# A change to a kernel

A Trainium2 kernel in Tile for eight cores. Each change is traced through the code before it is run; then its result is given, and at the end why.

## The inputs

From the reference program:

~~~python
kernel_name = 'mk_adaln_d1_jaxref_r4_0504c2'
~~~

The reference program's inputs, by name, type and shape, before any split over the cores:

~~~text
L0_attn_x: bfloat16 [2, 2048, 256]
L0_attn_w_attn: bfloat16 [256, 2056]
L0_attn_w_proj: bfloat16 [1024, 256]
L0_attn_ln_w: bfloat16 [64]
L0_ffn_Wr: bfloat16 [8, 256]
L0_ffn_W1: bfloat16 [8, 256, 1024]
L0_ffn_b1: bfloat16 [8, 1024]
L0_ffn_W2: bfloat16 [8, 1024, 256]
L0_ffn_b2: bfloat16 [8, 256]
L0_ffn_fw1: bfloat16 [256, 1024]
L0_ffn_fb1: bfloat16 [1024]
L0_ffn_fw2: bfloat16 [1024, 256]
L0_ffn_fb2: bfloat16 [256]
L0_c: bfloat16 [2, 256]
L0_wmod: bfloat16 [256, 1536]
~~~

## The kernel

This version passes the check below. Parts that the changes do not touch are left out, as marked.

~~~python
import math
import numpy as np
import concourse.bass as bass
from concourse import mybir
from concourse.act_sets import SETS
from concourse.kernels.custom_comms.operand import DstId, remote_transfer
from concourse.libnrt import PhysicalAddress, get_dma_mask_from_physical, logical_to_physical_core_id
F32 = mybir.dt.float32
BF16 = mybir.dt.bfloat16
U32 = mybir.dt.uint32
ALU = mybir.AluOpType
ACTF = mybir.ActivationFunctionType
AX = mybir.AxisListType
T = 2048
D = 256
NC4 = 4
E = 8
I = 1024
SLOT = 64
BIG = 1000.0
def input_shard_spec():
    return {"L0_attn_x": ("core_a", None, None), "L0_c": ("core_a", None)}
def _bf16(a):
    import ml_dtypes
    return np.asarray(a, dtype=np.float32).astype(ml_dtypes.bfloat16)
def _rope_tables():
    d = 64
    div = (2.0 * np.pi / float(T) ** (np.arange(0, d, 2, dtype=np.float32) / d)).astype(np.float32)
    ang = np.arange(T, dtype=np.float32)[:, None] * div[None, :]
    sin = np.repeat(np.sin(ang), 2, axis=-1).astype(np.float32)
    cos = np.repeat(np.cos(ang), 2, axis=-1).astype(np.float32)
    sgn = np.where(np.arange(d) % 2 == 0, -1.0, 1.0)
    cosT = np.concatenate([cos.T, cos.T], 0)
    sinT = np.concatenate([(sin * sgn).T, (sin * sgn).T], 0)
    return cosT, sinT
def _mean_free_basis():
    n = 64
    u = np.zeros((n, n))
    for k in range(1, n):
        u[k] = math.sqrt(2.0 / n) * np.cos(math.pi * (np.arange(n) + 0.5) * k / n)
    return u
NARMS = 512
LN_EXP_SET = next(i for i, s in enumerate(SETS) if s.name == "natural_log_exp_and_others")
# ... lines 44 to 56 left out
def kernel(tc, ins, outs):
# ... lines 58 to 62 left out
    c_in, wmod = ins["L0_c"], ins["L0_wmod"]
# ... lines 64 to 67 left out
    cos_d = nc.inline_tensor(_bf16(cosT), name="cosT")
    sin_d = nc.inline_tensor(_bf16(sinT), name="sinT")
    U = _mean_free_basis()
# ... lines 71 to 73 left out
    ub_d = nc.inline_tensor(_bf16(ublk), name="ublk")
# ... lines 75 to 83 left out
    cf = np.concatenate([np.eye(128), tri, np.ones((128, 128)), np.tile(np.arange(64.0), (128, 1)), np.tile(BIG + np.arange(64.0), (128, 1))], 1).astype(np.float32)
    smalls = np.concatenate([sqs, np.full((128, 1), 1e-5), np.full((128, 1), math.e), np.full((128, 1), -0.5)], 1).astype(np.float32)
    sm_d = nc.inline_tensor(smalls, name="smalls")
    cf_d = nc.inline_tensor(cf, name="cf32")
    NCF = cf.shape[1]
    from contextlib import ExitStack
    with ExitStack() as st:
        const = st.enter_context(tc.tile_pool(name="const", bufs=1))
        wk = st.enter_context(tc.tile_pool(name="wk", bufs=2))
        sm = st.enter_context(tc.tile_pool(name="sm", bufs=4))
        pS = st.enter_context(tc.tile_pool(name="pS", bufs=4, space=bass.MemoryType.PSUM))
        pacc = st.enter_context(tc.tile_pool(name="pacc", bufs=2, space=bass.MemoryType.PSUM))
        pm_ = st.enter_context(tc.tile_pool(name="pm", bufs=2, space=bass.MemoryType.PSUM))
        att = ExitStack()
        apool = att.enter_context(tc.tile_pool(name="apool", bufs=5))
        ap1 = att.enter_context(tc.tile_pool(name="ap1", bufs=1))
        def sbank():
            return pS.tile([128, 512], F32, name="sb", tag="sb")
        def yacc(cols=512):
            return pacc.tile([128, cols], F32, name="yacc", tag="yacc")
        def acc(cols=512, dt=F32):
            return pm_.tile([128, cols], dt, name="acc", tag="acc")
        nc.scalar.add_instruction(mybir.InstLoadActFuncSet(act_func_set_id=LN_EXP_SET, name=nc.get_next_instruction_name(), ins=[], outs=[]))
        cfs = const.tile([128, NCF], F32, name="cfs")
        smc = const.tile([128, 4], F32, name="smc")
        cbs = const.tile([128, 256], BF16, name="cbs")
        identb = const.tile([128, 128], BF16, name="identb_s")
        ubs = const.tile([128, 128], BF16, name="ubs")
        cT = const.tile([128, 2], BF16, name="cT")
        wmod_s = ap1.tile([128, 2, 1536], BF16, name="wmod_s")
        xs = ap1.tile([128, 16, D], BF16, name="xs")
        wqk = ap1.tile([128, 2, 6, 64], BF16, name="wqk")
        wsw = ap1.tile([128, 2, 6, 64], BF16, name="wsw")
        wv0 = ap1.tile([128, 2, 128], BF16, name="wv0")
        wv = ap1.tile([128, 2, 130], BF16, name="wv")
        coss = ap1.tile([128, T], BF16, name="coss")
        sins = ap1.tile([128, T], BF16, name="sins")
        wp0 = ap1.tile([128, 4, 2, D], BF16, name="wp0")
        wpp = const.tile([128, 8, D], BF16, name="wpp")
        lnw = const.tile([128, 1], F32, name="lnw")
        lnwb = const.tile([128, 1], BF16, name="lnwb")
        xown = const.tile([128, 4, D], BF16, name="xown")
        wr0 = const.tile([8, D], BF16, name="wr0")
        b2s = const.tile([8, D], BF16, name="b2s")
        b1b = const.tile([64, 128], BF16, name="b1b")
        b1s = const.tile([128, E, 8], F32, name="b1s")
        w1s = const.tile([128, E, 2, I], BF16, name="w1s")
        w2s = const.tile([128, E, 8, D], BF16, name="w2s")
        xr = x[0].rearrange("(n p) d -> p n d", p=128)
        wmr = wmod.rearrange("(k p) n -> p k n", p=128)
        war = w_attn.rearrange("(k p) n -> p k n", p=128)
        nc.sync.dma_start(out=xs[:, 0:4, :], in_=xr[:, 0:4, :])
        nc.scalar.dma_start(out=cT[:], in_=c_in[0].rearrange("(k p) -> p k", p=128))
        nc.scalar.dma_start(out=wmod_s[:, :, 0:512], in_=wmr[:, :, 0:512])
        nc.scalar.dma_start(out=ubs[:], in_=ub_d[:, :])
        nc.sync.dma_start(out=smc[:], in_=sm_d[:, :])
        nc.sync.dma_start(out=identb[:], in_=ident_d[:, :])
        nc.sync.dma_start(out=wqk[:, :, 4:6, :].rearrange("p k h d -> p k (h d)"), in_=war[:, :, bass.ds(j * 128 + 1024, 128)])
        for kt in range(2):
            for a in range(2):
                nc.sync.dma_start(out=wqk[:, kt, 2 * a:2 * a + 2, :],
                                  in_=war[:, kt, bass.ds(j * 256, 256)].rearrange("p (v a d) -> p a v d", v=2, a=2)[:, a])
        nc.sync.dma_start(out=wv0[:], in_=war[:, :, bass.ds(j * 128 + 1536, 128)])
        nc.sync.dma_start(out=wv[:, :, 128:130], in_=war[:, :, bass.ds(j * 2 + 2048, 2)])
        nc.sync.dma_start(out=coss[:, 0:1024], in_=cos_d[:, 0:1024])
        nc.sync.dma_start(out=sins[:, 0:1024], in_=sin_d[:, 0:1024])
        nc.sync.dma_start(out=xs[:, 4:8, :], in_=xr[:, 4:8, :])
        nc.sync.dma_start(out=cfs[:], in_=cf_d[:, :])
        nc.sync.dma_start(out=cbs[:], in_=cb_d[:, :])
        nc.sync.dma_start(out=wmod_s[:, :, 512:1536], in_=wmr[:, :, 512:1536])
        nc.sync.dma_start(out=xs[:, 8:12, :], in_=xr[:, 8:12, :])
        nc.sync.dma_start(out=coss[:, 1024:2048], in_=cos_d[:, 1024:2048])
        nc.sync.dma_start(out=sins[:, 1024:2048], in_=sin_d[:, 1024:2048])
        nc.sync.dma_start(out=xs[:, 12:16, :], in_=xr[:, 12:16, :])
        for s in range(2):
            nc.sync.dma_start(out=lnwb[64 * s:64 * s + 64, :], in_=ln_w.rearrange("(p o) -> p o", o=1))
        for s in range(4):
            src = w_proj[s * 256:s * 256 + 256, :].rearrange("(v q d) n -> v d q n", v=2, q=2)
            for v in range(2):
                nc.sync.dma_start(out=wp0[64 * v:64 * v + 64, s, :, :], in_=src[v])
        xown_r = x[0].rearrange("(c q) d -> q c d", q=512)
        nc.sync.dma_start(out=xown[:], in_=xown_r[bass.ds(j * 128, 128), :, :])
        nc.sync.dma_start(out=wr0[:], in_=Wr[:, :])
        nc.sync.dma_start(out=b2s[:], in_=b2[:, :])
        nc.sync.dma_start(out=b1b[:], in_=b1.rearrange("e (m p) -> (e m) p", p=128))
        for e in range(E):
            nc.sync.dma_start(out=w1s[:, e, :, :], in_=W1[e].rearrange("(k p) n -> p k n", p=128))
            nc.sync.dma_start(out=w2s[:, e, :, :], in_=W2[e].rearrange("(m p) n -> p m n", p=128))
        ident_f = cfs[:, 0:128]
        tri_f = cfs[:, 128:256]
        ones_f = cfs[:, 256:384]
# ... lines 175 to 182 left out
        sg = const.tile([128, 2], F32, name="sg")
        sil = const.tile([128, 2], BF16, name="sil")
        silb = ap1.tile([128, 2, 128], BF16, name="silb")
# ... lines 186 to 190 left out
        modc = const.tile([128, 8], F32, name="modc")
        gates = const.tile([128, 2, D], F32, name="gates")
        def mod_half(hf):
            pm = acc(4)
            for i in range(4):
                m = 6 * hf + i
                for kt in range(2):
                    nc.tensor.matmul(pm[:, i:i + 1], lhsT=wmod_s[:, kt, m * 128:(m + 1) * 128], rhs=sil[:, kt:kt + 1],
                                     start=(kt == 0), stop=(kt == 1))
            nc.vector.tensor_copy(modc[:, 4 * hf:4 * hf + 2], pm[:, 0:2])
            nc.vector.tensor_scalar_add(modc[:, 4 * hf + 2:4 * hf + 4], pm[:, 2:4], 1.0)
        def gate_rows():
            for i, m in enumerate((2, 5)):
                pg = acc(D)
                for kt in range(2):
                    nc.tensor.matmul(pg[:], lhsT=silb[:, kt, :], rhs=wmod_s[:, kt, m * D:(m + 1) * D],
                                     start=(kt == 0), stop=(kt == 1))
                yield
                sgn = wk.tile([128, D], F32, name="sgn")
                gv = gates[:, i, :]
                nc.vector.tensor_copy(gv, pg[:])
                nc.vector.tensor_scalar(sgn[:], gv, 0.0, 2.0, ALU.is_ge, ALU.mult)
                nc.vector.scalar_tensor_tensor(gv, gv, -1.0, gv, ALU.mult, ALU.max)
                nc.vector.tensor_scalar_max(gv, gv, 0.25)
                nc.vector.scalar_tensor_tensor(gv, sgn[:], -1.0, gv, ALU.add, ALU.mult)
                load["D"] += 1500
                yield
        wvT = ap1.tile([128, 256], BF16, name="wvT")
        def qkv_weights():
            nc.gpsimd.tensor_copy(wsw[:, :, :, 0::2], wqk[:, :, :, 1::2])
            nc.gpsimd.tensor_copy(wsw[:, :, :, 1::2], wqk[:, :, :, 0::2])
            pt = acc(256, BF16)
            for kt in range(2):
                nc.tensor.transpose(pt[:, kt * 128:kt * 128 + 128], wv0[:, kt, :], identb[:])
            nc.vector.tensor_copy(wvT[:], pt[:])
            pv = acc(256)
            for kt in range(2):
                nc.tensor.matmul(pv[:, kt * 128:kt * 128 + 128], lhsT=wvT[:, kt * 128:kt * 128 + 128], rhs=ubs[:], start=True, stop=True)
            nc.vector.tensor_copy(wv[:, :, 0:128], pv[:].rearrange("p (k n) -> p k n", k=2))
        hT = ap1.tile([128, 2, T], BF16, name="hT")
        qT = ap1.tile([128, 3, T], BF16, name="qT")
        vs = ap1.tile([128, 16, 2, 64], BF16, name="vs")
        run = const.tile([128, 2], F32, name="run")
        nc.vector.memset(run[:], 0.0)
        load = {"A": 0.0, "D": 0.0, "P": 0.0}
        def ln_qkv(c):
            yield
            mv = sm.tile([128, 4, 2], F32, name="mv")
            bs = sm.tile([128, 4, 6], F32, name="bs")
# ... lines 240 to 246 left out
            rs = sm.tile([128, 4], F32, name="rs")
            nc.scalar.activation(rs[:], mv[:, :, 1], ACTF.Ln, bias=eps5)
            nc.scalar.activation(rs[:], rs[:], ACTF.Exp, scale=-0.5)
            load["A"] += 300
            yield
            yield
            xn = wk.tile([128, 4, D], BF16, name="xn")
# ... lines 254 to 256 left out
            yield
            pt = acc(1024, BF16)
            for kt in range(2):
                for i in range(4):
                    nc.tensor.transpose(pt[:, kt * 512 + i * 128:kt * 512 + i * 128 + 128], xn[:, i, kt * 128:kt * 128 + 128], identb[:])
            yield
            for kt in range(2):
                nc.scalar.activation(hT[:, kt, c * 512:c * 512 + 512], pt[:, kt * 512:kt * 512 + 512], ACTF.Identity,
                                     bias=modc[:, kt:kt + 1], scale=modc[:, 2 + kt:3 + kt])
                load["A"] += 664
            yield
            cs = slice(c * 512, c * 512 + 512)
            pz = acc(8)
            pzr = pz[:].rearrange("p (i n) -> p i n", i=4)
            for i in range(4):
                for kt in range(2):
                    lh = hT[:, kt, c * 512 + i * 128:c * 512 + i * 128 + 128]
                    nc.tensor.matmul(pzr[:, i, :], lhsT=lh, rhs=wv[:, kt, 128:130], start=(kt == 0), stop=(kt == 1))
            yield
            z = sm.tile([128, 4, 2], F32, name="z")
            az = sm.tile([128, 4, 2], F32, name="az")
            lg = sm.tile([128, 8, 2], F32, name="lg")
            nc.vector.tensor_scalar_add(z[:], pzr[:, :, :], 6.906768)
            nc.vector.scalar_tensor_tensor(az[:], z[:], -1.0, z[:], ALU.mult, ALU.max)
            yield
            late = []
            for m in (2, 0, 1):
                pq = [acc(), acc()]
                for w_i, w in ((1, wsw), (0, wqk)):
                    for kt in range(2):
                        nc.tensor.matmul(pq[w_i][:], lhsT=w[:, kt, 2 * m:2 * m + 2, :].rearrange("p h d -> p (h d)"),
                                         rhs=hT[:, kt, cs], start=(kt == 0), stop=(kt == 1))
                yield
                if m == 2:
                    nc.scalar.activation(az[:], az[:], ACTF.Exp, scale=-1.0)
                    nc.scalar.activation(az[:], az[:], ACTF.Ln, bias=1.0)
                    load["A"] += 200
                t2 = wk.tile([128, 512], BF16, name="t2")
                m1 = wk.tile([128, 512], BF16, name="m1")
                nc.scalar.copy(t2[:], pq[1][:])
                nc.vector.tensor_mul(m1[:], pq[0][:], coss[:, cs])
                nc.gpsimd.tensor_mul(t2[:], t2[:], sins[:, cs])
                load["A"] += 478
                load["D"] += 602 + 335
                load["P"] += 1107
                for m_, m1_, t2_ in late:
                    nc.vector.tensor_add(qT[:, m_, cs], m1_[:], t2_[:])
                late = [(m, m1, t2)]
                if m == 0:
                    nc.vector.scalar_tensor_tensor(lg[:, 0:4, :], z[:], 0.0, az[:], ALU.min, ALU.subtract)
                    nc.vector.tensor_copy(lg[:, 4, :], run[:])
                    for i in range(3):
                        nc.vector.tensor_add(lg[:, 5 + i, :], lg[:, 4 + i, :], lg[:, i, :])
                    nc.vector.tensor_add(run[:], lg[:, 7, :], lg[:, 3, :])
                    load["D"] += 450
                yield
            pv, pG = acc(), acc(8)
            pvr = pv[:].rearrange("p (i n) -> p i n", i=4)
            nc.tensor.matmul(pG[:], lhsT=tri_f, rhs=lg[:, 0:4, :].rearrange("p a b -> p (a b)"), start=True, stop=False)
            nc.tensor.matmul(pG[:], lhsT=ones_f, rhs=lg[:, 4:8, :].rearrange("p a b -> p (a b)"), start=False, stop=True)
            for i in range(4):
                for kt in range(2):
                    lh = hT[:, kt, c * 512 + i * 128:c * 512 + i * 128 + 128]
                    nc.tensor.matmul(pvr[:, i, :], lhsT=lh, rhs=wv[:, kt, 0:128], start=(kt == 0), stop=(kt == 1))
            yield
            wdec = sm.tile([128, 4, 2], F32, name="wdec")
            nc.scalar.activation(wdec[:].rearrange("p a b -> p (a b)"), pG[:], ACTF.Exp, scale=-1.0)
            load["A"] += 100
            for m_, m1_, t2_ in late:
                nc.vector.tensor_add(qT[:, m_, cs], m1_[:], t2_[:])
            for i in range(4):
                nc.vector.tensor_mul(vs[:, 4 * c + i, :, :], pvr[:, i, :].rearrange("p (v d) -> p v d", v=2),
                                     wdec[:, i, :].unsqueeze(2).broadcast_to([128, 2, 64]))
            nc.vector.tensor_copy(vs[:, 4 * c:4 * c + 4, :, 0], wdec[:])
            load["D"] += 900
            yield
        yrecv = [const.tile([128, 4, 2, 128], BF16, name=f"yrecv{c}") for c in range(4)]
        sq_n = [0]
        ysends = {}
        def s_mm(c, p, si):
            off = max(0, si - 4 * c) * 128
            pss = [sbank(), sbank()]
            for h in range(2):
                hp = slice(64 * h, 64 * h + 64)
                nc.tensor.matmul(pss[h][:, off:], lhsT=qT[hp, 2, si * 128:si * 128 + 128],
                                 rhs=qT[hp, p, c * 512 + off:c * 512 + 512], start=True, stop=True)
            return c, p, si, off, pss, apool.tile([128, 2, 512], BF16, name="at", bufs=8)
        def squares(unit):
            c, p, si, off, pss, at = unit
            f = (512 - off) / 512
            for h in range(2):
# ... lines 348 to 353 left out
                else:
                    s0 = apool.tile([128, 512], BF16, name="s0", bufs=4)
# ... lines 356 to 367 left out
        acs, sent, step_no = {}, {}, [0]
        def av(unit):
            c, p, si, off, _, at = unit
            first, last = si == 4 * c, si == (4 * c - 1 if c else 3)
            if first:
                acs[c, p] = yacc()
            for h in range(2):
                nc.tensor.matmul(acs[c, p][64 * h:64 * h + 64, off:], lhsT=vs[:, si, h, :], rhs=at[:, h, off:],
                                 start=first, stop=last, skip_group_check=True)
            return last
        def norm(cc, c, p):
            yield
            if p == 0:
                ysends[c] = apool.tile([128, 4, 2, 128], BF16, name="ysend", bufs=2)
            ysend, ac = ysends[c], acs[c, p]
            sq = wk.tile([128, 512], BF16, name="sq")
            nc.scalar.activation(sq[:], ac[:], ACTF.Square, scale=sqscale)
            load["A"] += 571
            yield
            pV = acc()
            nc.tensor.matmul(pV[:], lhsT=ohead_b, rhs=sq[:], start=True, stop=True)
            yield
            r = wk.tile([128, 512], F32, name="r")
            nc.scalar.activation(r[:], pV[:], ACTF.Ln)
            nc.scalar.activation(r[:], r[:], ACTF.Exp, scale=-0.5)
            load["A"] += 998
            yield
            yield
            nc.vector.tensor_mul(ysend[:, 0:4, p, :], ac[:].rearrange("p (s t) -> p s t", s=4), r[:].rearrange("p (s t) -> p s t", s=4))
            load["D"] += 602
            yield
            if p == 1:
                yield
                exchange(cc, c)
                sent[c] = step_no[0]
                yield
        def exchange(cc, c):
            ysend, recv = ysends[c], cc.sems[c]
            for arm in tc.SwitchCoreId([mybir.EngineType.Pool], n=NARMS):
                cc.remote_dma_fused([
                    remote_transfer(
                        dst_ids=[DstId(rid=pa.rid, pnc=pa.pnc)], dma_engine_mask=mask, remote_sem=recv.sem,
                        src=ysend[:, t % 4, :, :], dst=yrecv[c][:, arm.logical % 4, :, :])
                    for t, pa, mask in group_writes(arm)
                ])
            cc.wait_inc(recv, 16, acquire=[yrecv[c][:]])
        def proj_weights():
            yield
            nc.vector.tensor_copy(lnw[:], lnwb[:])
            ul = ap1.tile([128, 128], BF16, name="ul")
            nc.vector.tensor_scalar_mul(ul[:], ubs[:], lnw[:])
            yield
            for sp in range(0, 8, 2):
                pws = [acc(D), acc(D)]
                for i in range(2):
                    nc.tensor.matmul(pws[i][:], lhsT=ul[:], rhs=wp0[:, sp // 2, i, :], start=True, stop=True)
                yield
                for i in range(2):
                    nc.vector.tensor_mul(wpp[:, sp + i, :], pws[i][:], gates[:, 0, :])
                load["D"] += 670
                yield
        wrT = const.tile([128, 2, 8], F32, name="wrT")
        b2g = const.tile([8, D], BF16, name="b2g")
        def router_weights():
            pr, pb = acc(16, BF16), acc(64, BF16)
            for kt in range(2):
                nc.tensor.transpose(pr[:, kt * 8:kt * 8 + 8], wr0[:, kt * 128:kt * 128 + 128], identb[0:8, 0:8])
            nc.tensor.transpose(pb[:], b1b[:], identb[0:64, 0:64])
            yield
            nc.vector.tensor_copy(wrT[:].rearrange("p a b -> p (a b)"), pr[:])
            nc.vector.tensor_mul(b2g[:], b2s[:], gates[0:8, 1, :])
            nc.vector.tensor_copy(b1s[:].rearrange("p a b -> p (a b)"), pb[:])
            yield
        x1 = const.tile([128, 4, D], F32, name="x1")
        xg = const.tile([128, 2, E, 4, SLOT], BF16, name="xg")
        selw = const.tile([128, 4, E, SLOT], BF16, name="selw")
        wtT = const.tile([8, 4, 128], BF16, name="wtT")
        def token_tile(c):
            pp = acc(D)
            for sp in range(8):
                nc.tensor.matmul(pp[:], lhsT=yrecv[c][:, sp // 2, sp % 2, :], rhs=wpp[:, sp, :], start=(sp == 0), stop=(sp == 7))
            yield
            nc.vector.tensor_add(x1[:, c, :], pp[:], xown[:, c, :])
            bs = sm.tile([128, 6], F32, name="bs2")
            mv = sm.tile([128, 2], F32, name="mv2")
            nc.vector.bn_stats(bs[:], x1[:, c, :])
            nc.vector.bn_aggr(mv[:], bs[:])
            rs = sm.tile([128, 1], F32, name="rs2")
# ... lines 456 to 469 left out
            xnf = wk.tile([128, D], F32, name="xnf")
            xnb = wk.tile([128, D], BF16, name="xnb")
# ... lines 472 to 479 left out
            h2T = wk.tile([128, 2, 128], F32, name="h2T")
# ... lines 481 to 488 left out
            lgt = sm.tile([128, 8], F32, name="lgt")
            nc.vector.tensor_copy(lgt[:], pl[:])
            top = sm.tile([128, 8], F32, name="top")
            idx = sm.tile([128, 8], U32, name="idx")
            nc.vector.max(top[:], lgt[:])
            nc.vector.max_index(idx[:], top[:], lgt[:])
            w12 = sm.tile([128, 2], F32, name="w12")
            ex = sm.tile([128, 1], F32, name="ex")
# ... lines 497 to 501 left out
            oh = sm.tile([128, 2, 8], F32, name="oh")
            nc.vector.tensor_tensor(oh[:], iota64[:, 0:8].unsqueeze(1).broadcast_to([128, 2, 8]),
                                    idx[:, 0:2].unsqueeze(2).broadcast_to([128, 2, 8]), ALU.is_equal)
            match = sm.tile([128, 8], BF16, name="match")
# ... lines 506 to 511 left out
            slot = sm.tile([128, 8], F32, name="slot")
            nc.vector.scalar_tensor_tensor(slot[:], match[:], BIG, pos[:], ALU.mult, ALU.add)
            sel = wk.tile([128, E, SLOT], BF16, name="sel")
# ... lines 515 to 519 left out
            ohw = sm.tile([128, 2, 8], F32, name="ohw")
            nc.vector.tensor_mul(ohw[:], oh[:], w12[:].unsqueeze(2).broadcast_to([128, 2, 8]))
            wtb = sm.tile([128, 8], BF16, name="wtb")
# ... lines 523 to 532 left out
            for kt in range(2):
                src = pgx[kt][:].rearrange("p (e s) -> p e s", e=E)
                if kt:
                    nc.scalar.activation(xg[:, kt, :, c, :], src, ACTF.Identity, bias=modc[:, 4 + kt:5 + kt], scale=modc[:, 6 + kt:7 + kt])
                else:
                    nc.vector.tensor_scalar(xg[:, kt, :, c, :], src, modc[:, 6 + kt:7 + kt], modc[:, 4 + kt:5 + kt], ALU.mult, ALU.add)
            nc.vector.tensor_mul(selw[:, c, :, :], sel[:], wtb[:].unsqueeze(2).broadcast_to([128, E, SLOT]))
            load["D"] += 1500
            load["A"] += 664
            yield
        def sel_transposes(ct):
            for eh in range(2):
                pst = sbank()
                for e in range(4 * eh, 4 * eh + 4):
                    for tau in range(2):
                        nc.tensor.matmul(pst[64 * tau:64 * tau + 64, e % 4 * 128:e % 4 * 128 + 128], lhsT=selw[:, 2 * ct + tau, e, :], rhs=identb[:],
                                         start=True, stop=True)
                nc.vector.tensor_copy(swT[:, ct, 4 * eh:4 * eh + 4, :].rearrange("p e t -> p (e t)"), pst[:])
        def expert1(e, ct):
            phs = [sbank(), sbank()]
            for hm in range(2):
                for m in range(4):
                    for kt in range(2):
                        nc.tensor.matmul(phs[hm][:, m * 128:m * 128 + 128], lhsT=w1s[:, e, kt, (4 * hm + m) * 128:(4 * hm + m) * 128 + 128],
                                         rhs=xg[:, kt, e, 2 * ct:2 * ct + 2, :].rearrange("p i s -> p (i s)"), start=(kt == 0), stop=(kt == 1))
            return phs
        def gelus(e, ct, phs):
            hb = moe.tile([128, 4, 128], F32, name="hb", bufs=3)
            nc.vector.tensor_add(hb[:], phs[0][:].rearrange("p (m s) -> p m s", m=4),
                                 b1s[:, e, 0:4].unsqueeze(2).broadcast_to([128, 4, 128]))
            nc.scalar.activation(gT[:, e, 0:4, ct * 128:ct * 128 + 128], hb[:], ACTF.Gelu)
            for m in range(4, 8):
                nc.scalar.activation(gT[:, e, m, ct * 128:ct * 128 + 128], phs[1][:, m * 128 - 512:m * 128 - 384], ACTF.Gelu, bias=b1s[:, e, m:m + 1])
        def expert2(e, ct):
            py = yacc(D)
            for m in range(8):
                nc.tensor.matmul(py[:], lhsT=gT[:, e, m, ct * 128:ct * 128 + 128], rhs=w2s[:, e, m, :], start=(m == 0), stop=(m == 7))
            return py
        def combine_start(ct):
            pcs = [acc(D) for _ in range(2)]
            for tau in range(2):
                nc.tensor.matmul(pcs[tau][:], lhsT=wtT[:, 2 * ct + tau, :], rhs=b2g[:], start=True, stop=False)
            return pcs
        def combine_add(ct, e, pcs):
            for tau in range(2):
                hp = slice(64 * tau, 64 * tau + 64)
                nc.tensor.matmul(pcs[tau][:], lhsT=swT[hp, ct, e, :], rhs=Y[hp, e, ct, :], start=False, stop=(e == E - 1))
        def combine_end(ct, pcs):
            for tau in range(2):
                nc.vector.tensor_add(obuf[:, 2 * ct + tau, :], pcs[tau][:], x1[:, 2 * ct + tau, :])
        def send_out(ct):
            with tc.collective(replica_groups=group, shared_outs=[every[ct][:]], sems=1) as cc:
                (recv,) = cc.sems
                inc = cc.remote_dma_broadcast_einops(every[ct][:], obuf[:, 2 * ct:2 * ct + 2, :], remote_sem=recv, repeat="R p c d -> S p R c d")
                cc.wait_inc(recv, inc, acquire=[every[ct][:]])
            for b in range(2):
                for k in range(2):
                    t0 = 512 * (2 * ct + k)
                    nc.sync.dma_start(out=out[b, t0:t0 + 512, :].rearrange("(j p) d -> p j d", p=128), in_=every[ct][:, 4 * b:4 * b + 4, k, :])
        def pump(g):
            return next(g, 0) is None and (next(g, 0) is None)
        def drain(*gens):
            gens = list(gens)
            while gens:
                gens = [g for g in gens if pump(g)]
        ET = mybir.EngineType
        order = {ET.PE, ET.Activation, ET.DVE, ET.Pool}
        with tc.manual_schedule(engines=order):
            g0, g1 = ln_qkv(0), ln_qkv(1)
            for _ in range(3):
                pump(g0)
            mod_half(0)
            qkv_weights()
            pump(g0)
            pump(g1)
            while pump(g0):
                pump(g1)
            drain(g1)
            mod_half(1)
        with tc.collective(replica_groups=group, shared_outs=[y[:] for y in yrecv], sems=4, alternate_barrier_sems=True) as cc:
            with tc.manual_schedule(engines=order):
                lnq = {2: ln_qkv(2), 3: ln_qkv(3)}
                bg = [(None, lnq[2]), (None, gate_rows()), (None, proj_weights()), (None, router_weights()), (None, lnq[3]),
                      (0, token_tile(0)), (1, token_tile(1)), (2, token_tile(2))]
                units = [(c, p, si) for c in range(NC4) for p in range(2) for si in list(range(4 * c, 4 * c + 4)) + list(range(4 * c))]
                pending, norms, active = [], [], []
                def ready(item):
                    return item[0] is None or (item[0] in sent and step_no[0] >= sent[item[0]] + 4)
                for g in range(0, len(units), 2):
                    step_no[0] += 1
                    c = units[g][0]
                    while lnq.get(c) in active:
                        if not pump(lnq[c]):
                            active.remove(lnq[c])
                    cur = [s_mm(*u) for u in units[g:g + 2]]
                    pending.append(cur)
                    fresh = []
                    if len(pending) > 2:
                        for u in pending.pop(0):
                            if av(u):
                                fresh.append(norm(cc, u[0], u[1]))
                    while len(active) < 2 and bg and ready(bg[0]):
                        active.append(bg.pop(0)[1])
                    now = norms + active
                    live = [w for w in now if next(w, 0) is None]
                    for u in cur:
                        squares(u)
                    live = [w for w in live if next(w, 0) is None]
                    norms = [w for w in norms if w not in now or w in live] + fresh
                    active = [w for w in active if w in live]
                for cur in pending:
                    for u in cur:
                        if av(u):
                            norms.append(norm(cc, u[0], u[1]))
                drain(*norms)
                drain(*active)
                for item in bg:
                    drain(item[1])
        att.close()
        moe = st.enter_context(tc.tile_pool(name="moe", bufs=1, reuse_waits="tile"))
        swT = moe.tile([128, 2, E, 128], BF16, name="swT")
        gT = moe.tile([128, E, 8, 256], BF16, name="gT")
        Y = moe.tile([128, E, 2, D], BF16, name="Y")
        obuf = moe.tile([128, 4, D], BF16, name="obuf")
        every = moe.tile([128, 8, 2, D], BF16, name="every0"), moe.tile([128, 8, 2, D], BF16, name="every1")
        with tc.manual_schedule(engines=order):
            tt3 = token_tile(3)
            todo = [(ct, e) for ct in range(2) for e in range(E)]
            pcs = None
            sel_transposes(0)
            for n in range(len(todo) + 1):
                if n < len(todo):
                    ct, e = todo[n]
                    if n == E:
                        drain(tt3)
                        sel_transposes(1)
                    phs = expert1(e, ct)
                if n:
                    ct2, e2 = todo[n - 1]
                    py = expert2(e2, ct2)
                if n < len(todo):
                    gelus(e, ct, phs)
                if n:
                    nc.vector.tensor_mul(Y[:, e2, ct2, :], py[:], gates[:, 1, :])
                    if ct2 == 0 and e2 == E - 1:
                        pcs = combine_start(0)
                        for e_ in range(E):
                            combine_add(0, e_, pcs)
                        combine_end(0, pcs)
                        send_out(0)
                        pcs = combine_start(1)
                    elif ct2 == 1 and e2:
                        combine_add(1, e2 - 1, pcs)
                if 2 <= n < E:
                    pump(tt3)
                    pump(tt3)
            combine_add(1, E - 1, pcs)
            combine_end(1, pcs)
            send_out(1)
~~~

## The check

Each version is built for the chip and then run in the instruction-level simulator with its race detector on. The run must end, and the outputs must be finite and agree with the reference within bounds. A version can fail by a data race, a semaphore race, a deadlock, NaN or inf, wrong values, a read of memory that it has not written, or a refusal by the build. The simulator fills memory that was never written with NaN and refuses most reads of bytes that still belong to an earlier tile. Tile gives a tile its slot at its first write; tiles of one tag take their slots in the order in which the code first writes them, while other ready work may be reordered; a deadlock over slots is found when the kernel is built.

## Change 1, to the kernel above

~~~diff
--- before.py
+++ after.py
@@ -106,14 +106,18 @@
         nc.scalar.add_instruction(mybir.InstLoadActFuncSet(act_func_set_id=LN_EXP_SET, name=nc.get_next_instruction_name(), ins=[], outs=[]))
         cfs = const.tile([128, NCF], F32, name="cfs")
         smc = const.tile([128, 4], F32, name="smc")
+        smg = const.tile([128, 1], F32, name="smg")
         cbs = const.tile([128, 256], BF16, name="cbs")
         identb = const.tile([128, 128], BF16, name="identb_s")
         ubs = const.tile([128, 128], BF16, name="ubs")
         cT = const.tile([128, 2], BF16, name="cT")
         wmod_s = ap1.tile([128, 2, 1536], BF16, name="wmod_s")
         xs = ap1.tile([128, 16, D], BF16, name="xs")
-        wqk = ap1.tile([128, 2, 6, 64], BF16, name="wqk")
-        wsw = ap1.tile([128, 2, 6, 64], BF16, name="wsw")
+        wq = ap1.tile([128, 2, 2, 2, 64], BF16, name="wq")
+        wk0 = ap1.tile([128, 2, 128], BF16, name="wk0")
+        wqs = ap1.tile([128, 2, 2, 128], BF16, name="wqs")
+        wks = ap1.tile([128, 2, 128], BF16, name="wks")
+        wqp = ap1.tile([128, 2, 2, 128], BF16, name="wqp")
         wv0 = ap1.tile([128, 2, 128], BF16, name="wv0")
         wv = ap1.tile([128, 2, 130], BF16, name="wv")
         coss = ap1.tile([128, T], BF16, name="coss")
@@ -133,28 +137,28 @@
         wmr = wmod.rearrange("(k p) n -> p k n", p=128)
         war = w_attn.rearrange("(k p) n -> p k n", p=128)
         nc.sync.dma_start(out=xs[:, 0:4, :], in_=xr[:, 0:4, :])
-        nc.scalar.dma_start(out=cT[:], in_=c_in[0].rearrange("(k p) -> p k", p=128))
-        nc.scalar.dma_start(out=wmod_s[:, :, 0:512], in_=wmr[:, :, 0:512])
-        nc.scalar.dma_start(out=ubs[:], in_=ub_d[:, :])
         nc.sync.dma_start(out=smc[:], in_=sm_d[:, :])
+        nc.sync.dma_start(out=cT[:], in_=c_in[0].rearrange("(k p) -> p k", p=128))
         nc.sync.dma_start(out=identb[:], in_=ident_d[:, :])
-        nc.sync.dma_start(out=wqk[:, :, 4:6, :].rearrange("p k h d -> p k (h d)"), in_=war[:, :, bass.ds(j * 128 + 1024, 128)])
-        for kt in range(2):
-            for a in range(2):
-                nc.sync.dma_start(out=wqk[:, kt, 2 * a:2 * a + 2, :],
-                                  in_=war[:, kt, bass.ds(j * 256, 256)].rearrange("p (v a d) -> p a v d", v=2, a=2)[:, a])
-        nc.sync.dma_start(out=wv0[:], in_=war[:, :, bass.ds(j * 128 + 1536, 128)])
-        nc.sync.dma_start(out=wv[:, :, 128:130], in_=war[:, :, bass.ds(j * 2 + 2048, 2)])
-        nc.sync.dma_start(out=coss[:, 0:1024], in_=cos_d[:, 0:1024])
-        nc.sync.dma_start(out=sins[:, 0:1024], in_=sin_d[:, 0:1024])
+        nc.sync.dma_start(out=wmod_s[:, :, 0:512], in_=wmr[:, :, 0:512])
+        ja = nc.scalar.partition_id() % 4
+        nc.scalar.dma_start(out=wk0[:], in_=war[:, :, bass.ds(ja * 128 + 1024, 128)])
+        nc.scalar.dma_start(out=wq[:].rearrange("p k v a d -> p k (v a d)"), in_=war[:, :, bass.ds(ja * 256, 256)])
+        nc.scalar.dma_start(out=wv[:, :, 128:130], in_=war[:, :, bass.ds(ja * 2 + 2048, 2)])
+        nc.scalar.dma_start(out=wv0[:], in_=war[:, :, bass.ds(ja * 128 + 1536, 128)])
+        nc.sync.dma_start(out=ubs[:], in_=ub_d[:, :])
+        nc.sync.dma_start(out=coss[:, 0:512], in_=cos_d[:, 0:512])
+        nc.sync.dma_start(out=sins[:, 0:512], in_=sin_d[:, 0:512])
+        nc.sync.dma_start(out=cfs[:], in_=cf_d[:, :])
         nc.sync.dma_start(out=xs[:, 4:8, :], in_=xr[:, 4:8, :])
-        nc.sync.dma_start(out=cfs[:], in_=cf_d[:, :])
+        nc.sync.dma_start(out=coss[:, 512:1024], in_=cos_d[:, 512:1024])
+        nc.sync.dma_start(out=sins[:, 512:1024], in_=sin_d[:, 512:1024])
         nc.sync.dma_start(out=cbs[:], in_=cb_d[:, :])
-        nc.sync.dma_start(out=wmod_s[:, :, 512:1536], in_=wmr[:, :, 512:1536])
         nc.sync.dma_start(out=xs[:, 8:12, :], in_=xr[:, 8:12, :])
         nc.sync.dma_start(out=coss[:, 1024:2048], in_=cos_d[:, 1024:2048])
         nc.sync.dma_start(out=sins[:, 1024:2048], in_=sin_d[:, 1024:2048])
         nc.sync.dma_start(out=xs[:, 12:16, :], in_=xr[:, 12:16, :])
+        nc.sync.dma_start(out=wmod_s[:, :, 512:1536], in_=wmr[:, :, 512:1536])
         for s in range(2):
             nc.sync.dma_start(out=lnwb[64 * s:64 * s + 64, :], in_=ln_w.rearrange("(p o) -> p o", o=1))
         for s in range(4):
@@ -216,9 +220,14 @@
                 load["D"] += 1500
                 yield
         wvT = ap1.tile([128, 256], BF16, name="wvT")
-        def qkv_weights():
-            nc.gpsimd.tensor_copy(wsw[:, :, :, 0::2], wqk[:, :, :, 1::2])
-            nc.gpsimd.tensor_copy(wsw[:, :, :, 1::2], wqk[:, :, :, 0::2])
+        def swap_weights():
+            nc.gpsimd.tensor_copy(wks[:, :, 0::2], wk0[:, :, 1::2])
+            nc.gpsimd.tensor_copy(wks[:, :, 1::2], wk0[:, :, 0::2])
+            for q in range(2):
+                nc.gpsimd.tensor_copy(wqp[:, :, q, :].rearrange("p k (v d) -> p k v d", v=2), wq[:, :, :, q, :])
+            nc.gpsimd.tensor_copy(wqs[:, :, :, 0::2], wqp[:, :, :, 1::2])
+            nc.gpsimd.tensor_copy(wqs[:, :, :, 1::2], wqp[:, :, :, 0::2])
+        def v_weights():
             pt = acc(256, BF16)
             for kt in range(2):
                 nc.tensor.transpose(pt[:, kt * 128:kt * 128 + 128], wv0[:, kt, :], identb[:])
@@ -230,8 +239,8 @@
         hT = ap1.tile([128, 2, T], BF16, name="hT")
         qT = ap1.tile([128, 3, T], BF16, name="qT")
         vs = ap1.tile([128, 16, 2, 64], BF16, name="vs")
-        run = const.tile([128, 2], F32, name="run")
-        nc.vector.memset(run[:], 0.0)
+        run = [const.tile([128, 2], F32, name=f"run{i}") for i in range(2)]
+        nc.vector.memset(run[0][:], 0.0)
         load = {"A": 0.0, "D": 0.0, "P": 0.0}
         def ln_qkv(c):
             yield
@@ -275,16 +284,17 @@
             yield
             z = sm.tile([128, 4, 2], F32, name="z")
             az = sm.tile([128, 4, 2], F32, name="az")
-            lg = sm.tile([128, 8, 2], F32, name="lg")
+            lg = sm.tile([128, 4, 2], F32, name="lg")
             nc.vector.tensor_scalar_add(z[:], pzr[:, :, :], 6.906768)
             nc.vector.scalar_tensor_tensor(az[:], z[:], -1.0, z[:], ALU.mult, ALU.max)
             yield
             late = []
             for m in (2, 0, 1):
                 pq = [acc(), acc()]
-                for w_i, w in ((1, wsw), (0, wqk)):
+                for w_i in (1, 0):
                     for kt in range(2):
-                        nc.tensor.matmul(pq[w_i][:], lhsT=w[:, kt, 2 * m:2 * m + 2, :].rearrange("p h d -> p (h d)"),
+                        w = (wk0, wks)[w_i][:, kt, :] if m == 2 else (wqp, wqs)[w_i][:, kt, m, :]
+                        nc.tensor.matmul(pq[w_i][:], lhsT=w,
                                          rhs=hT[:, kt, cs], start=(kt == 0), stop=(kt == 1))
                 yield
                 if m == 2:
@@ -304,16 +314,14 @@
                 late = [(m, m1, t2)]
                 if m == 0:
                     nc.vector.scalar_tensor_tensor(lg[:, 0:4, :], z[:], 0.0, az[:], ALU.min, ALU.subtract)
-                    nc.vector.tensor_copy(lg[:, 4, :], run[:])
-                    for i in range(3):
-                        nc.vector.tensor_add(lg[:, 5 + i, :], lg[:, 4 + i, :], lg[:, i, :])
-                    nc.vector.tensor_add(run[:], lg[:, 7, :], lg[:, 3, :])
-                    load["D"] += 450
+                    load["D"] += 80
                 yield
             pv, pG = acc(), acc(8)
             pvr = pv[:].rearrange("p (i n) -> p i n", i=4)
-            nc.tensor.matmul(pG[:], lhsT=tri_f, rhs=lg[:, 0:4, :].rearrange("p a b -> p (a b)"), start=True, stop=False)
-            nc.tensor.matmul(pG[:], lhsT=ones_f, rhs=lg[:, 4:8, :].rearrange("p a b -> p (a b)"), start=False, stop=True)
+            nc.tensor.matmul(pG[:], lhsT=tri_f, rhs=lg[:].rearrange("p a b -> p (a b)"), start=True, stop=False)
+            for i in range(3):
+                nc.tensor.matmul(pG[:, 2 * i + 2:8], lhsT=ones_f, rhs=lg[:, i:i + 1, :].broadcast_to([128, 3 - i, 2]), start=False, stop=False)
+            nc.tensor.matmul(pG[:], lhsT=ones_f, rhs=run[c % 2][:].unsqueeze(1).broadcast_to([128, 4, 2]), start=False, stop=True)
             for i in range(4):
                 for kt in range(2):
                     lh = hT[:, kt, c * 512 + i * 128:c * 512 + i * 128 + 128]
@@ -328,6 +336,9 @@
                 nc.vector.tensor_mul(vs[:, 4 * c + i, :, :], pvr[:, i, :].rearrange("p (v d) -> p v d", v=2),
                                      wdec[:, i, :].unsqueeze(2).broadcast_to([128, 2, 64]))
             nc.vector.tensor_copy(vs[:, 4 * c:4 * c + 4, :, 0], wdec[:])
+            lsum = sm.tile([128, 2], F32, name="lsum")
+            nc.vector.tensor_reduce(lsum[:], lg[:].rearrange("p a b -> p b a"), axis=AX.X, op=ALU.add)
+            nc.vector.tensor_add(run[1 - c % 2][:], run[c % 2][:], lsum[:])
             load["D"] += 900
             yield
         yrecv = [const.tile([128, 4, 2, 128], BF16, name=f"yrecv{c}") for c in range(4)]
@@ -392,15 +403,13 @@
             nc.scalar.activation(r[:], r[:], ACTF.Exp, scale=-0.5)
             load["A"] += 998
             yield
-            yield
             nc.vector.tensor_mul(ysend[:, 0:4, p, :], ac[:].rearrange("p (s t) -> p s t", s=4), r[:].rearrange("p (s t) -> p s t", s=4))
             load["D"] += 602
             yield
             if p == 1:
-                yield
                 exchange(cc, c)
                 sent[c] = step_no[0]
-                yield
+            yield
         def exchange(cc, c):
             ysend, recv = ysends[c], cc.sems[c]
             for arm in tc.SwitchCoreId([mybir.EngineType.Pool], n=NARMS):
@@ -438,6 +447,13 @@
             nc.vector.tensor_mul(b2g[:], b2s[:], gates[0:8, 1, :])
             nc.vector.tensor_copy(b1s[:].rearrange("p a b -> p (a b)"), pb[:])
             yield
+        def weights_later():
+            mod_half(1)
+            yield
+            yield
+            yield from gate_rows()
+            yield from proj_weights()
+            yield from router_weights()
         x1 = const.tile([128, 4, D], F32, name="x1")
         xg = const.tile([128, 2, E, 4, SLOT], BF16, name="xg")
         selw = const.tile([128, 4, E, SLOT], BF16, name="selw")
@@ -542,7 +558,7 @@
             yield
         def sel_transposes(ct):
             for eh in range(2):
-                pst = sbank()
+                pst = acc()
                 for e in range(4 * eh, 4 * eh + 4):
                     for tau in range(2):
                         nc.tensor.matmul(pst[64 * tau:64 * tau + 64, e % 4 * 128:e % 4 * 128 + 128], lhsT=selw[:, 2 * ct + tau, e, :], rhs=identb[:],
@@ -598,21 +614,22 @@
         ET = mybir.EngineType
         order = {ET.PE, ET.Activation, ET.DVE, ET.Pool}
         with tc.manual_schedule(engines=order):
+            swap_weights()
             g0, g1 = ln_qkv(0), ln_qkv(1)
-            for _ in range(3):
+            for i in range(4):
                 pump(g0)
-            mod_half(0)
-            qkv_weights()
-            pump(g0)
-            pump(g1)
+                if i == 1:
+                    mod_half(0)
+            n = 0
             while pump(g0):
+                n += 1
+                if n == 3:
+                    v_weights()
                 pump(g1)
-            drain(g1)
-            mod_half(1)
         with tc.collective(replica_groups=group, shared_outs=[y[:] for y in yrecv], sems=4, alternate_barrier_sems=True) as cc:
             with tc.manual_schedule(engines=order):
-                lnq = {2: ln_qkv(2), 3: ln_qkv(3)}
-                bg = [(None, lnq[2]), (None, gate_rows()), (None, proj_weights()), (None, router_weights()), (None, lnq[3]),
+                lnq = {1: g1, 2: ln_qkv(2), 3: ln_qkv(3)}
+                bg = [(None, g1), (None, lnq[2]), (None, lnq[3]), (None, weights_later()),
                       (0, token_tile(0)), (1, token_tile(1)), (2, token_tile(2))]
                 units = [(c, p, si) for c in range(NC4) for p in range(2) for si in list(range(4 * c, 4 * c + 4)) + list(range(4 * c))]
                 pending, norms, active = [], [], []
@@ -644,10 +661,12 @@
                     for u in cur:
                         if av(u):
                             norms.append(norm(cc, u[0], u[1]))
-                drain(*norms)
                 drain(*active)
                 for item in bg:
                     drain(item[1])
+                phs = [expert1(0, 0), expert1(1, 0)]
+                drain(*norms)
+                nc.scalar.activation(smg[:], smc[:, 1:2], ACTF.Gelu)
         att.close()
         moe = st.enter_context(tc.tile_pool(name="moe", bufs=1, reuse_waits="tile"))
         swT = moe.tile([128, 2, E, 128], BF16, name="swT")
@@ -657,33 +676,30 @@
         every = moe.tile([128, 8, 2, D], BF16, name="every0"), moe.tile([128, 8, 2, D], BF16, name="every1")
         with tc.manual_schedule(engines=order):
             tt3 = token_tile(3)
-            todo = [(ct, e) for ct in range(2) for e in range(E)]
-            pcs = None
+            todo = [(e, ct) for ct in range(2) for e in range(E)]
+            gelus(*todo[0], phs[0])
+            gelus(*todo[1], phs[1])
             sel_transposes(0)
-            for n in range(len(todo) + 1):
-                if n < len(todo):
-                    ct, e = todo[n]
-                    if n == E:
+            for n, (e, ct) in enumerate(todo):
+                py = expert2(e, ct)
+                if n + 2 < len(todo):
+                    if n + 2 == E:
                         drain(tt3)
-                        sel_transposes(1)
-                    phs = expert1(e, ct)
-                if n:
-                    ct2, e2 = todo[n - 1]
-                    py = expert2(e2, ct2)
-                if n < len(todo):
-                    gelus(e, ct, phs)
-                if n:
-                    nc.vector.tensor_mul(Y[:, e2, ct2, :], py[:], gates[:, 1, :])
-                    if ct2 == 0 and e2 == E - 1:
-                        pcs = combine_start(0)
-                        for e_ in range(E):
-                            combine_add(0, e_, pcs)
-                        combine_end(0, pcs)
-                        send_out(0)
-                        pcs = combine_start(1)
-                    elif ct2 == 1 and e2:
-                        combine_add(1, e2 - 1, pcs)
-                if 2 <= n < E:
+                    phs = expert1(*todo[n + 2])
+                nc.vector.tensor_mul(Y[:, e, ct, :], py[:], gates[:, 1, :])
+                if n + 2 < len(todo):
+                    gelus(*todo[n + 2], phs)
+                if n == E:
+                    pcs = combine_start(0)
+                    for e_ in range(E):
+                        combine_add(0, e_, pcs)
+                    combine_end(0, pcs)
+                    send_out(0)
+                    sel_transposes(1)
+                    pcs = combine_start(1)
+                elif n > E:
+                    combine_add(1, e - 1, pcs)
+                if 2 <= n < E - 2:
                     pump(tt3)
                     pump(tt3)
             combine_add(1, E - 1, pcs)
~~~

### Trace

1. Hunks, in order.
   - New tile `smg`. `wqk`/`wsw` are replaced by `wq`, `wk0`, `wqs`, `wks`, `wqp` in `ap1`.
   - The loads are reordered, and four of them move to the Activation queue with `ja`.
   - `qkv_weights` splits into `swap_weights` (Pool) and `v_weights` (PE, DVE, tag acc).
   - `run` becomes two tiles, and `lg` shrinks to [128, 4, 2].
   - The q/k matmuls select the new weights. The prefix sum moves into `pG`, with a new `lsum`.
   - `norm` loses yields.
   - New `weights_later` chains `mod_half(1)`, `gate_rows`, `proj_weights` and `router_weights`.
   - `sel_transposes` takes acc instead of sb.
   - The prologue no longer drains g1, and `bg` is reordered.
   - The tail drains `norms` last, after two early `expert1` calls, and a Gelu into `smg` follows.
   - The expert loop is software-pipelined by two.

2. Weights. `wq` is laid out (k, v, a, d), and its load fills 256 contiguous columns per k. `wqp[:, :, q, :]`, viewed as [128, 2, 2, 64], takes `wq[:, :, :, q, :]`, also [128, 2, 2, 64]. That is the old `"p (v a d) -> p a v d"` selection with a = q. The swaps exchange even and odd columns, as before. Pool touches only SBUF here. `ja` is the partition id mod 4 on the queue that uses it, with `j`'s offsets; the line defining `j` is left out. The weights grow by 4096 − 3072 = 1024 bytes per partition, which is small.

3. Prefix sum. Old `lg[:, 4+i]` held run plus the sums of the earlier tiles. New: the `ones_f` matmul for i adds `lg[:, i]` to columns 2i+2..7, which are exactly the later tiles, and the last matmul adds `run[c % 2]` to all eight. Only the `tri_f` matmul has start=True, and it covers all eight columns, so the later ones accumulate on set bits, as the Trainium skill's page on PSUM describes. Values agree.

4. Is `run[1]` written before g1's `pG` reads it? g0 writes it in its last segment. g0 receives 8 nexts before g1 receives any, and g1 keeps trailing. `run[0]` for chunk 2 comes from g1's end, and g1 is ahead of `lnq[2]`. The order of tracing closes this.

5. Prologue. `ln_qkv` has 16 printed yields plus h from left-out lines. `mod_half(0)` comes after 4 nexts; the hT activations that need `modc` fall between yields 5+h and 6+h, so they come later. `v_weights` comes after 8 + 6 = 14 nexts, and `pv` reads `wv[:, kt, 0:128]` after yield 14+h, so the write is first. With odd h, `v_weights` could fall while two `pq` tiles hold both acc slots and the DVE read of `pq[0]` is not yet issued; the left-out lines decide h, so no finding is drawn.

6. Main loop: when does each member of `bg` become active? Two units per step: c=0 takes steps 1–4, c=1 5–12, c=2 13–24, c=3 25–40. Each active generator gets two nexts a step. At step 1 `active` = [g1, lnq[2]]. g1 entered with roughly 8+h yields consumed, has eight nexts in steps 1–4, and `while lnq.get(c) in active` finishes it at step 5 at the latest. Then `lnq[3]` joins at step 5.

7. With h = 2 as a sample, `lnq[2]` has 18 yields; 18 are consumed after step 9 and it ends in step 10. At step 11 `weights_later` joins. `lnq[3]`, started at step 5, has 18 consumed after step 13 and ends in step 14. At step 15 `active` = [weights_later], so the next item `(0, token_tile(0))` may enter if `ready`.

8. Is it ready? The last c=0 units are issued at step 4; `len(pending) > 2` gives their `av` at step 6, and the norm starts at step 7. Its yields: two in step 7, two in step 8, then at step 9 the ysend product, followed by `exchange` and `sent[0] = 9`. The test `step_no[0] >= sent[item[0]] + 4` holds from step 13. So `token_tile(0)` enters at step 15.

9. What has `weights_later` emitted by then? Steps 11–14 give 8 nexts: two yields after `mod_half(1)`, four from `gate_rows`, two from `proj_weights` (the empty first one and the one after `ul`). The ninth next, first in step 15, emits only the first pair of `pws` matmuls. The first `nc.vector.tensor_mul(wpp[:, sp + i, :], ...)` is in the tenth next, and the last pair of `wpp` is written in the sixteenth, at step 18.

10. `token_tile` has no opening yield. Its first next at step 15 emits `matmul(pp[:], lhsT=yrecv[c][...], rhs=wpp[:, sp, :])` for all sp 0..7. The list order is weights_later, then token_tile, so this follows the ninth next and precedes the tenth. No printed line writes `wpp` earlier: it is a `const` tile filled only in `proj_weights`. Dependencies follow the traced order, so the later writes can only be ordered after this read. Even if sp 0 and 1 had been written, sp 2..7 would not be.

11. Does h rescue it? `lnq[2]` and `lnq[3]` have the same length and start four steps apart, so `weights_later` starts about four steps before `lnq[3]` ends, while it needs eight steps to finish `wpp`. With a long h, `lnq[2]` is forced at step 13, when `lnq[3]` has 16 nexts. `wpp` would finish at step 20, and `lnq[3]` would have to last past step 19, which needs h of about 14 or more. Seven left-out lines of statistics and three of normalisation do not make that likely. With h = 1 the token tile enters at step 14, with eight nexts done. Same failure.

12. Did the earlier order protect this? `bg` placed `proj_weights` and `router_weights` before `lnq[3]`, ahead of the token tiles. The new list has the token tiles after one long chain, with a second active place free. `wrT`, filled by `router_weights` near the chain's end, is exposed to the same overlap; its reader is in left-out lines.

13. Remaining places. `expert1(0,0)` and `expert1(1,0)` take all four sb banks and read xg columns of tiles 0 and 1, which are drained before. `gelus` frees the banks before `expert1(*todo[2])`. At n = 6 `drain(tt3)` precedes `expert1` for ct 1. At n = 8 all `Y[:, 0..7, 0]` are written, and `sel_transposes(1)` takes its acc slots before `combine_start(1)`. Combine covers e = 0..6 in n = 9..15 and 7 afterwards. `smg` reads `smc[:, 1:2]`, which is loaded. These close.

14. Weighing: the possible slot cycle of step 5 rests on unseen lines. The read of `wpp` before any write follows from printed counts for every plausible h. The forecast is a read of never-written memory in `token_tile(0)`'s first matmuls; the NaN that would follow is its consequence.

Verdict before the run: it reads memory that it has not written, or goes out of bounds (chance of passing: 7 in 100).

### Result

The version was refused by the build.

~~~text
ValueError: Not enough space for pool "ap1" with 56.28125 kb per partition, max_allocated=0 in MemoryType.SB. There was 55.34375 kb per partition left
Pool allocated at kernel.py:131
~~~

## Trying a fix

The build asks 56.28125 kb per partition for `ap1` and has 55.34375 kb left: 0.9375 kb, or 960 bytes, too much. `wqk` and `wsw` took 1536 bytes each. `wq`, `wqs` and `wqp` take 1024 each and `wk0` and `wks` 512 each, so the change adds 1024 bytes; step 2 called that small. A repair must take at least 960 bytes out of `ap1`. `wq` only stages the load until Pool fills `wqp`, and the 1024-byte tag of `sgn` in `wk` is idle until `gate_rows`, so `wq` can borrow it, keeping the single load. The other new weight tiles are read by every chunk. Behind this waits the fault of steps 9 and 10: `token_tile(0)` reads `wpp` before `weights_later` fills it. It must enter only once `active` is empty.

~~~diff
--- before.py
+++ after.py
@@ -114,5 +114,5 @@
         wmod_s = ap1.tile([128, 2, 1536], BF16, name="wmod_s")
         xs = ap1.tile([128, 16, D], BF16, name="xs")
-        wq = ap1.tile([128, 2, 2, 2, 64], BF16, name="wq")
+        wq = wk.tile([128, 2, 2, 2, 64], BF16, name="wq", tag="sgn")
         wk0 = ap1.tile([128, 2, 128], BF16, name="wk0")
         wqs = ap1.tile([128, 2, 2, 128], BF16, name="wqs")
@@ -211,5 +211,5 @@
                                      start=(kt == 0), stop=(kt == 1))
                 yield
-                sgn = wk.tile([128, D], F32, name="sgn")
+                sgn = wk.tile([128, D], F32, name="sgn", tag="sgn")
                 gv = gates[:, i, :]
                 nc.vector.tensor_copy(gv, pg[:])
@@ -635,5 +635,5 @@
                 pending, norms, active = [], [], []
                 def ready(item):
-                    return item[0] is None or (item[0] in sent and step_no[0] >= sent[item[0]] + 4)
+                    return item[0] is None or (not active and item[0] in sent and step_no[0] >= sent[item[0]] + 4)
                 for g in range(0, len(units), 2):
                     step_no[0] += 1
~~~

`ap1` falls by 1024 bytes to 55.28125 kb, under 55.34375 kb, while `wk` keeps its size. `wq` is written first of its tag and its last readers are the copies in `swap_weights`, so neither `sgn` write can close a cycle. With `active` empty, `weights_later` has written `wpp` and `wrT`, and token tiles run one at a time. The remaining risk is an order over the two acc slots in left-out lines, or a second refusal that the first one hid. Chance of passing: 77 in 100.

The patched version passed the check.

The run confirms that the build now fits and the version passes; it was not run on a chip. The space fault is cured, but `not active` orders more than needed. No run tested that hunk alone. "must take at least 960 bytes out of `ap1`" is false: room freed in `const` or `wk` counts too. So is "only once `active` is empty": waiting for `weights_later` suffices. Overlap of token tiles in the main loop is given up.

## Why change 1 failed

The SBUF pools open at one time share one space per partition, and each tag counts with its largest padded tile times its `bufs`.

With each tile padded to 32 bytes, the printed `ap1` tiles of the failing version sum to 57632 bytes: `wmod_s` 6144, `xs` 8192, the five new weight tiles 4096, `wv0` 512, `wv` 544, `coss` and `sins` 8192, `wp0` 4096, `silb` 512, `wvT` 512, `hT` 8192, `qT` 12288, `vs` 4096, `ul` 256.

The change also added 64 bytes to `const`, with `smg` and the second `run`; in `sm`, `lsum` cancels what the smaller `lg` saves. Before the change, by this count, 56608 bytes were needed and 56736 available: 128 bytes protected the passing kernel.

The trace in hindsight. Step 2 went wrong: "The weights grow by 4096 − 3072 = 1024 bytes per partition, which is small." The figure is right, but room was assumed without a sum. Step 4 undercounts without harm: the test `while pump(g0)` runs before the first `pump(g1)`, so g0 is ten nexts ahead, not 8, and its order stands.

The Trainium skill's SBUF page gives about 208 KiB usable, 212992 bytes. Printed tiles alone, padded, take 104832 in `const`, 23552 in `wk`, 3200 in `sm` and 24576 in `apool`. At most 56832 remain for `ap1`, so left-out tiles could only worsen an overflow of at least 800.

The `wpp` read before its writes, in steps 7 to 10, was placed first although a refused build leaves no program. No run shows it, but it is likely real, since it follows from the printed counts for plausible h. The patched version removes that order with `not active` inside `ready`: `token_tile(0)` waits until `weights_later` has been exhausted.

To carry over. When a change adds tiles to a kernel whose SBUF is nearly full, sum the tags of all SBUF pools open at one time, each with its largest tile padded and multiplied by `bufs`, against the usable size; where lines are left out, the printed tags give a lower bound. Here about 1 KiB of growth exceeded a margin of 128 bytes.
